# A change to a kernel

A Trainium2 kernel in Tile for eight cores. Each change is traced through the code before it is run; then its result is given, and at the end why.

## The inputs

From the reference program:

~~~python
kernel_name = 'mk_recurrent_d1_jaxref_r8_79795c'
~~~

The reference program's inputs, by name, type and shape, before any split over the cores:

~~~text
L0_attn_X: bfloat16 [8, 512, 128]
L0_attn_W_KQV: bfloat16 [384, 128]
L0_attn_W_O: bfloat16 [128, 128]
L0_ffn_norm_scale: bfloat16 [128]
L0_ffn_gate_w: bfloat16 [128, 8]
L0_ffn_gate_b: bfloat16 [8]
L0_ffn_mlp1_w: bfloat16 [8, 128, 512]
L0_ffn_mlp1_b: bfloat16 [8, 512]
L0_ffn_mlp2_w: bfloat16 [8, 256, 128]
L0_ffn_mlp2_b: bfloat16 [8, 128]
~~~

## The kernel

This version passes the check below.

~~~python
from contextlib import ExitStack
import numpy as np
import ml_dtypes
import concourse.bass as bass
from concourse import libnrt, mybir
BF = mybir.dt.bfloat16
F32 = mybir.dt.float32
ACT = mybir.ActivationFunctionType
ALU = mybir.AluOpType
ENG = mybir.EngineType
NH, DH, S, D, E = 16, 8, 512, 128, 8
ALPHA, LIMIT, EPS = 1.702, 7.0, 1e-5
WB_PARTS = ((0, 2), (2, 8))
SAFE_SCORE = 60.0
SILU_CAP = ALPHA * LIMIT / (1.0 + float(np.exp(-ALPHA * LIMIT)))
ORDER = (
    "lg:P rA:D xt:P gm0:P lm11:P xe:A qp2:P si0:A gm1:P la11:D qp1:P gm3:P qx2:D qx1:D si1:A kp1:P kp2:P gm6:P "
    "kx1:D qad:L lm00:P kx2:D lm01:P la00:D si3:A kad:L th:A si6:A gm5:P la01:D lm51:P rB:D la51:D qm2:L lm20:P "
    "la20:D qm3:L gm4:P si5:A gm7:P gq:D lm61:P la61:D lm31:P wtr:P la31:D km0:L si4:A gm2:P si7:A vm:P gk:L "
    "ga:L lm50:P S111:P km2:L wtc:D gmm:P la50:D bp:L si2:A lm71:P M111:P gr:D gt:P tl:A X111:A S511:P M511:P "
    "la71:D gf:D X511:A qm0:L lm60:P vc:D la60:D qm1:L if km1:L lm30:P S011:P V111:P S411:P V511:P lm70:P km3:L "
    "X011:A S611:P la30:D X411:A lm21:P S711:P M011:L V011:P X611:A M411:L X711:A mn0:D S211:P X211:A mn2:D "
    "mn6:D M611:L la70:D lm10:P wm0:D mm0:D M711:L S311:P X311:A V411:P V611:P S301:P V711:P mm6:D la21:D X301:A "
    "mn3:D mm2:D S310:P pr0:D mn7:D X310:A mm5:D lm40:P mn1:D M211:L S210:P se0:P M311:L la10:D S010:P V211:P "
    "wm6:D xa:P X210:A S110:P lm41:P X010:A S710:P sb:P mm3:D V010:P wm2:L V210:P pr2:L X110:A pr6:D S510:P "
    "M301:L V110:P mn5:D V311:P wm3:D mn4:D mm7:D wm7:L la41:D mm1:D wm1:D la40:D X710:A S410:P se2:P X510:A "
    "S610:P wm5:L V310:P X410:A V410:P S501:P pr3:D se6:P wm4:D X610:A S601:P V610:P pr1:D V710:P X501:A S001:P "
    "V510:P pr5:D X601:A S101:P X001:A se3:P S701:P se1:P X101:A S201:P M501:L on1:D V301:P mm4:D pr7:D M001:L "
    "X701:A S401:P M101:L V001:P M601:D V601:P V101:P X201:A M201:L M701:D V501:P se7:P V201:P V701:P X401:A "
    "M401:D V401:P se5:P pr4:D se4:P on0:D tp1:P tc1:D sp1:P ta1:A g21:D og1:D tp0:P tc0:D sp0:P ta0:A g20:D "
    "og0:D"
)
def input_shard_spec():
    return {"L0_attn_X": (("core_a", "core_b", "hbm"), None, None)}
def _tables():
    bf = ml_dtypes.bfloat16
    p = np.arange(128)
    inv = 1.0 / 10000.0 ** (2.0 * ((p % DH) // 2) / DH)
    ang = inv[:, None] * np.arange(S)[None, :]
    sgn = np.where(p % 2 == 0, -1.0, 1.0)[:, None]
    rot = np.concatenate([np.cos(ang), sgn * np.sin(ang)], axis=1).astype(bf)
    qpos = (2 * np.arange(64)[None, :] + np.arange(2)[:, None]).reshape(1, 128)
    causal = np.where(qpos < p[:, None], -1e30, 0.0)
    per_head = p[:, None] // DH == np.arange(NH)[None, :]
    idm = np.concatenate([np.eye(128), np.eye(128)[p ^ 1], causal, per_head, causal == 0.0], axis=1).astype(bf)
    iota = np.tile(np.arange(8, dtype=np.float32), (128, 1))
    hm = ((p[:, None] // DH) % 4 == np.arange(4)[None, :]).astype(np.float32)
    return rot, idm, np.concatenate([iota, hm], axis=1).astype(np.float32)
def bview(t, offset, dims):
    a = t[:] if not isinstance(t, bass.AP) else t
    return bass.AP(a.tensor, a.offset + offset, [list(a.ap[0])] + [list(d) for d in dims])
def kernel(tc, ins, outs):
    nc = tc.nc
    X = ins["L0_attn_X"]
    out = outs[0]
    rot_np, idm_np, io_np = _tables()
    rot_d = nc.inline_tensor(rot_np, name="tab_rot")
    idm_d = nc.inline_tensor(idm_np, name="tab_idm")
    io_d = nc.inline_tensor(io_np, name="tab_io")
    wt_d = nc.dram_tensor("wt_scratch", [8, S], BF)
    with (
        tc.sbuf_pool(name="sb", bufs=1) as sb,
        tc.sbuf_pool(name="wk", bufs=3) as wk,
        tc.psum_pool(name="ps", bufs=2) as ps,
        ExitStack() as late,
        tc.manual_schedule(engines={ENG.PE, ENG.Activation, ENG.DVE, ENG.Pool}),
    ):
        x = sb.tile([128, 4, D], BF, name="x")
        nc.sync.dma_start(out=x[:].rearrange("p (h j) d -> p h (j d)", h=2),
                          in_=X[0].rearrange("(h p j) d -> p h (j d)", h=2, j=2))
        idt = sb.tile([128, 384 + NH + 128], BF, name="idt")
        nc.scalar.dma_start(out=idt[:], in_=idm_d[:, :])
        ident = idt[:, 0:128]
        nsc = sb.tile([128, 1], BF, name="nsc")
        nc.gpsimd.dma_start(out=nsc[:], in_=ins["L0_ffn_norm_scale"][:].unsqueeze(1))
        gw = sb.tile([128, E], BF, name="gw")
        nc.gpsimd.dma_start(out=gw[:], in_=ins["L0_ffn_gate_w"][:, :])
        b1 = sb.tile([128, E, 4], BF, name="b1")
        nc.gpsimd.dma_start(out=b1[:], in_=ins["L0_ffn_mlp1_b"][:, :].rearrange("e (p k) -> p e k", k=4))
        gb = sb.tile([128, E], BF, name="gb")
        nc.gpsimd.dma_start(out=gb[:], in_=ins["L0_ffn_gate_b"][:].partition_broadcast(128))
        io = sb.tile([128, 12], F32, name="io")
        nc.gpsimd.dma_start(out=io[:], in_=io_d[:, :])
        b2r = sb.tile([8, D], BF, name="b2r")
        nc.gpsimd.dma_start(out=b2r[:], in_=ins["L0_ffn_mlp2_b"][:, :])
        w1 = sb.tile([128, E, 512], BF, name="w1")
        def load_w1(e0, e1):
            nc.sync.dma_start(out=w1[:, e0:e1, :], in_=ins["L0_ffn_mlp1_w"][e0:e1].rearrange("e d f -> d e f"))
        wkqv = sb.tile([128, 3, D], BF, name="wkqv")
        nc.sync.dma_start(out=wkqv[:], in_=ins["L0_attn_W_KQV"][:, :].rearrange("(c e) d -> e c d", e=128))
        load_w1(0, 2)
        wo = sb.tile([128, D], BF, name="wo")
        nc.sync.dma_start(out=wo[:], in_=ins["L0_attn_W_O"][:, :])
        rot = sb.tile([128, 2 * S], BF, name="rot")
        nc.sync.dma_start(out=rot[:], in_=rot_d[:, :])
        C, Sn = rot[:, 0:S], rot[:, S:2 * S]
        load_w1(2, 5)
        load_w1(5, 8)
        w2 = sb.tile([128, E, 2, D], BF, name="w2")
        nc.sync.dma_start(out=w2[:], in_=ins["L0_ffn_mlp2_w"][:, :, :].rearrange("e (p c) d -> p e c d", c=2))
        warm = sb.tile([128, 1], F32, name="warm")
        nc.vector.memset(warm[:], 1.0)
        nc.scalar.activation(warm[:], warm[:], ACT.Sqrt)
        dummy = sb.tile([128, S], BF, name="dummy")
        nc.vector.memset(dummy[:], 0.0)
        every = sb.tile([128, 2, 8, 2 * D], BF, name="every")
        ev_flat = every[:].rearrange("p h r c -> p (h r c)")
        nc.vector.memset(ev_flat[:, 0:2048], 0.0)
        nc.scalar.copy(ev_flat[:, 2048:4096].rearrange("p (k c) -> p k c", k=4),
                       dummy[:].unsqueeze(1).to_broadcast([128, 4, S]))
        wpad = sb.tile([128, 4, 128], BF, name="wpad")
        nc.gpsimd.memset(wpad[:], 0.0)
        fb = sb.tile([128, 4, D], BF, name="fb")
        nc.vector.memset(fb[:], 0.0)
        qm = sb.tile([128, 4, S], BF, name="qm")
        nc.vector.memset(qm[:], 0.0)
        NPZ = 8
        pzs = [sb.tile([128, 4, 256], BF, name=f"pz{i}") for i in range(NPZ)]
        b2p = sb.tile([128, D], BF, name="b2p")
        st = sb.tile([128, 4, 6], F32, name="st")
        mv = sb.tile([128, 4, 2], F32, name="mv")
        for t in range(4):
            nc.vector.bn_stats(st[:, t, :], x[:, t, :])
        for t in range(4):
            nc.vector.bn_aggr(mv[:, t, :], st[:, t, :])
        mean, var = mv[:, :, 0], mv[:, :, 1]
        ve = sb.tile([128, 2, 4], F32, name="ve")
        s8 = sb.tile([128, 2, 4], F32, name="s8")
        r8 = sb.tile([128, 2, 4], F32, name="r8")
        nm1 = sb.tile([128, 4], F32, name="nm1")
        nc.vector.tensor_scalar(ve[:, 0, :], var, EPS, None, ALU.add)
        nc.vector.tensor_scalar(ve[:, 1, :], var, 1.0 + EPS, EPS * EPS, ALU.mult, ALU.add)
        nc.scalar.activation(s8[:], ve[:], ACT.Sqrt)
        nc.scalar.activation(warm[:], warm[:], ACT.Silu)
        ns32 = sb.tile([128, 1], F32, name="ns32")
        nc.scalar.copy(ns32[:], nsc[:])
        nc.vector.reciprocal(r8[:], s8[:])
        r1 = r8[:, 0, :]
        xn = sb.tile([128, 4, D], BF, name="xn")
        zt = sb.tile([128, 4, D], BF, name="zt")
        for t in range(4):
            nc.vector.tensor_scalar(zt[:, t, :], x[:, t, :], mv[:, t, 0:1], r8[:, 1, t:t + 1], ALU.subtract, ALU.mult)
        nc.vector.scalar_tensor_tensor(nm1[:], mean, -1.0, r1, ALU.mult, ALU.mult)
        vx = sb.tile([128, 4, NH, DH + 1], BF, name="vx")
        nc.gpsimd.memset(vx[:], 1.0)
        for pz in pzs[:4]:
            nc.gpsimd.memset(pz[:, :, 0:64], 0.0)
        def xn_dve(t):
            nc.vector.tensor_scalar(xn[:, t, :], x[:, t, :], mv[:, t, 0:1], r1[:, t:t + 1], ALU.subtract, ALU.mult)
        xn_dve(0)
        for t in (2, 3):
            nc.gpsimd.tensor_scalar(xn[:, t, :], x[:, t, :], r1[:, t:t + 1], nm1[:, t:t + 1], ALU.mult, ALU.add)
        b1g = sb.tile([128, E, 2], F32, name="b1g")
        b1l = sb.tile([128, E, 2], F32, name="b1l")
        b1v = b1[:].rearrange("p e (c two) -> p e c two", two=2)
        nc.scalar.mul(b1g[:], b1v[:, :, :, 0], ALPHA)
        tT = sb.tile([128, S], BF, name="tT")
        xnT = sb.tile([128, S], BF, name="xnT")
        wT = sb.tile([128, 6, 128], BF, name="wT")
        wTp = sb.tile([128, S], BF, name="wTp")
        wB = sb.tile([128, E, S], BF, name="wB")
        sl = sb.tile([128, E, 2, S], BF, name="sl")
        kr = sb.tile([128, S], BF, name="kr")
        qr = sb.tile([128, S], BF, name="qr")
        kmh = sb.tile([128, 4, S], BF, name="kmh")
        def w1s(e, c, lin):
            return bview(w1, e * 512 + 2 * c + lin, [[4, 128]])
        gts = {}
        def glu_mm(e):
            g = gts[e] = ps.tile([128, 2, S], F32, tag="s", name="g")
            for c in range(2):
                nc.tensor.matmul(g[:, c, :], lhsT=w1s(e, c, 0), rhs=tT[:], start=True, stop=True)
        def silu(e):
            for c in range(2):
                nc.scalar.activation(sl[:, e, c, :], gts[e][:, c, :], ACT.Silu, scale=ALPHA, bias=b1g[:, e, c:c + 1])
        def silu_gate(e):
            glu_mm(e)
            silu(e)
        pl = late.enter_context(tc.psum_pool(name="pl", bufs=2, reuse_waits="tile"))
        early = late.enter_context(ExitStack())
        px = early.enter_context(tc.psum_pool(name="px", bufs=2))
        def mtile(shape, dt=F32):
            return px.tile(shape, dt, tag="x", name="x_p")
        def ltile(shape, dt=F32):
            return pl.tile(shape, dt, tag="l", name="l")
        pt = mtile([128, S])
        for _ in range(10):
            nc.tensor.matmul(pt[:], lhsT=dummy[:, 0:128], rhs=dummy[:], start=True, stop=True)
        pa = mtile([128, 4, 128])
        for c in range(2):
            nc.tensor.matmul(pa[:, 2 * c:2 * c + 2, :], lhsT=wkqv[:, c, :], rhs=idt[:, 0:256], start=True, stop=True)
        pb_ = ltile([128, 2, 128], BF)
        nc.tensor.transpose(pb_[:, 0, :], wkqv[:, 2, :], ident)
        nc.tensor.transpose(pb_[:, 1, :], wo[:], ident)
        nc.gpsimd.tensor_scalar(b1l[:], b1v[:, :, :, 1], 1.0, None, ALU.add)
        nc.scalar.copy(wT[:, 0:4, :], pa[:])
        nc.scalar.copy(wT[:, 4:6, :], pb_[:])
        for pz in pzs[4:]:
            nc.gpsimd.memset(pz[:, :, 0:64], 0.0)
        nc.gpsimd.memset(b2p[:], 0.0)
        pt = ltile([128, S], BF)
        for t in range(4):
            nc.tensor.transpose(pt[:, t * 128:(t + 1) * 128], zt[:, t, :], ident)
        nc.vector.tensor_scalar(tT[:], pt[:], ns32[:], None, ALU.mult)
        xn_dve(1)
        mine = sb.tile([128, 4, D], BF, name="mine")
        att = sb.tile([128, 4, D], BF, name="att")
        gate = sb.tile([128, 4, D], F32, name="gate")
        tz = sb.tile([128, 4, D], F32, name="tz")
        rsc = float(DH) ** -0.5
        lcs, scs, acts, pbs, sps, ops = {}, {}, {}, {}, {}, {}
        bank = {}
        eng_of = {"P": nc.tensor, "A": nc.scalar, "D": nc.vector, "L": nc.gpsimd}
        def copy(eng, dst, src):
            (eng.copy if eng is nc.scalar else eng.tensor_copy)(dst, src)
        lg = sb.tile([128, 4, E], F32, name="lg")
        mx = sb.tile([128, 4, 8], F32, name="mx")
        mi = sb.tile([128, 4, 8], mybir.dt.uint32, name="mi")
        dv = sb.tile([128, 4], F32, name="dv")
        pk = sb.tile([128, 2, 4], F32, name="pk")
        th_t = sb.tile([128, 4], F32, name="th")
        eqs = [sb.tile([128, 4, 8], F32, name=f"eq{k}") for k in range(2)]
        def lg_mm(eng):
            p = bank["lg"] = mtile([128, 4, E])
            for t in range(4):
                nc.tensor.matmul(p[:, t, :], lhsT=tT[:, t * 128:(t + 1) * 128], rhs=gw[:], start=True, stop=True)
        def rA(eng):
            nc.vector.tensor_tensor(lg[:], bank["lg"][:], gb[:].unsqueeze(1).to_broadcast([128, 4, E]), ALU.add)
            for t in range(4):
                nc.vector.max(mx[:, t, :], lg[:, t, :])
            for t in range(4):
                nc.vector.max_index(mi[:, t, :], mx[:, t, :], lg[:, t, :])
            nc.vector.tensor_tensor(dv[:], mx[:, :, 0], mx[:, :, 1], ALU.subtract)
        def th(eng):
            nc.scalar.activation(th_t[:], dv[:], ACT.Tanh, scale=0.5)
        def rB(eng):
            iob = io[:, 0:8].unsqueeze(1).to_broadcast([128, 4, 8])
            for k in range(2):
                nc.vector.tensor_tensor(eqs[k][:], iob, mi[:, :, k:k + 1].to_broadcast([128, 4, 8]), ALU.is_equal)
            for k in range(2):
                nc.vector.tensor_scalar(pk[:, k, :], th_t[:], (0.5 - k) / ALPHA, 0.5 / ALPHA, ALU.mult, ALU.add)
            for k in range(2):
                nc.vector.tensor_tensor(eqs[k][:], eqs[k][:], pk[:, k, :].unsqueeze(2).to_broadcast([128, 4, 8]), ALU.mult)
            nc.vector.tensor_tensor(wpad[:, :, 0:8], eqs[0][:], eqs[1][:], ALU.add)
        def wtr(eng):
            p = bank["wt"] = mtile([128, S], BF)
            for t in range(4):
                nc.tensor.transpose(p[:, t * 128:(t + 1) * 128], wpad[:, t, :], ident)
        def wtc(eng):
            nc.vector.tensor_copy(wTp[:], bank["wt"][:])
            nc.sync.dma_start(out=wt_d[:, :], in_=wTp[0:8, :])
            for lo, hi in WB_PARTS:
                nc.sync.dma_start(out=wB[:, lo:hi, :], in_=wt_d[lo:hi, :].partition_broadcast(128))
        def xt(eng):
            p = bank["xt"] = mtile([128, S])
            for t in range(4):
                nc.tensor.matmul(bview(p, (t // 2) * 256 + t % 2, [[2, 128]]), lhsT=xn[:, t, :], rhs=ident,
                                 start=True, stop=True, skip_group_check=True)
        def xe(eng):
            copy(eng, xnT[:], bank["xt"][:])
        rots = {}
        def rot_p(eng, n, i):
            p = bank[n, i] = ltile([128, S])
            nc.tensor.matmul(p[:], lhsT=wT[:, 2 * (n == "q") + i - 1, :], rhs=xnT[:], start=True, stop=True)
        def rot_x(eng, n, i):
            r = rots[n, i] = wk.tile([128, S], BF, name=f"rp{i}")
            nc.vector.tensor_tensor(r[:], bank[n, i][:], (C, Sn)[i - 1], ALU.mult)
        def rot_add(eng, n):
            eng.tensor_tensor((kr if n == "k" else qr)[:], rots[n, 1][:], rots[n, 2][:], ALU.add)
        def kmask(eng, j):
            mask = io[:, 8 + j:9 + j]
            if eng is nc.scalar:
                nc.scalar.mul(kmh[:, j, :], kr[:], mask)
            else:
                eng.tensor_scalar(kmh[:, j, :], kr[:], mask, 1.0, ALU.mult, ALU.mult)
        def qspread(eng, g):
            copy(eng, qm[32 * g:32 * g + 32, g, :], qr[32 * g:32 * g + 32, :])
        def vm(eng):
            p = bank["v"] = mtile([128, 4, D])
            for t in range(4):
                nc.tensor.matmul(p[:, t, :], lhsT=xnT[:, t * 128:(t + 1) * 128], rhs=wT[:, 4, :], start=True, stop=True)
        def vc(eng):
            copy(eng, vx[:, :, :, 0:DH], bank["v"][:].rearrange("p t (h d) -> p t h d", d=DH))
        py = []
        def ypool():
            if not py:
                early.close()
                py.append(late.enter_context(tc.psum_pool(name="py", bufs=1, reuse_waits="tile")))
            return py[0]
        def lm(eng, e, c):
            p = bank["l", e, c] = ltile([128, S])
            nc.tensor.matmul(p[:], lhsT=w1s(e, c, 1), rhs=tT[:], start=True, stop=True)
        def la(eng, e, c):
            if e not in lcs:
                lcs[e] = wk.tile([128, 2, S], BF, name="lc", bufs=8)
            lc, p = lcs[e], bank["l", e, c]
            if eng is nc.scalar:
                nc.scalar.activation(lc[:, c, :], p[:], ACT.Identity, bias=b1l[:, e, c:c + 1])
            else:
                nc.vector.tensor_tensor(lc[:, c, :], p[:], b1l[:, e, c:c + 1].to_broadcast([128, S]), ALU.add)
        def mn(eng, e):
            sc = scs[e] = wk.tile([128, 2, S], BF, name="sc", bufs=8)
            nc.vector.tensor_scalar(sc[:], sl[:, e], SILU_CAP, None, ALU.min)
        def mm_(eng, e):
            nc.vector.tensor_scalar(lcs[e][:], lcs[e][:], LIMIT + 1.0, 1.0 - LIMIT, ALU.min, ALU.max)
        def wm(eng, e):
            eng.tensor_tensor(scs[e][:], scs[e][:], wB[:, e, :].unsqueeze(1).to_broadcast([128, 2, S]), ALU.mult)
        def product(eng, e):
            act = acts[e] = wk.tile([128, 2, S], BF, name="act", bufs=8)
            eng.tensor_tensor(act[:], lcs[e][:], scs[e][:], ALU.mult)
        def second(eng, e):
            first = "y" not in bank
            if first:
                bank["y"] = ypool().tile([128, 4, D], F32, tag="y", name="y_p")
            y_p, act = bank["y"], acts[e]
            for t in range(4):
                for c in range(2):
                    nc.tensor.matmul(y_p[:, t, :], lhsT=act[:, c, t * 128:(t + 1) * 128], rhs=w2[:, e, c, :],
                                     start=first and t == 0 and c == 0, stop=False, skip_group_check=True)
        def bias_rows(eng):
            nc.gpsimd.tensor_scalar(b2p[0:8, :], b2r[:], ALPHA, None, ALU.mult)
        def second_bias(eng):
            for t in range(4):
                nc.tensor.matmul(bank["y"][:, t, :], lhsT=wTp[:, t * 128:(t + 1) * 128], rhs=b2p[:], start=False,
                                 stop=False, skip_group_check=True)
        def halves(half):
            return slice(2 * half, 2 * half + 2)
        def y_add(eng):
            for t in range(4):
                nc.tensor.matmul(bank["y"][:, t, :], lhsT=ident, rhs=xn[:, t, :], start=False, stop=False,
                                 skip_group_check=True)
        def z_tanh(eng, half):
            r = halves(half)
            nc.scalar.activation(tz[:, r, :], bank["y"][:, r, :], ACT.Tanh, scale=0.5)
        def z_gate(eng, half):
            r = halves(half)
            nc.vector.scalar_tensor_tensor(gate[:, r, :], tz[:, r, :], 1.0, bank["y"][:, r, :], ALU.add, ALU.mult)
        def heads(u):
            j, g = u // 2, 2 * (u % 2)
            return (4 * g + j, 4 * g + 4 + j)
        npz = [0]
        def scores(eng, u, half, diag):
            sp = sps[u, half, diag] = ps.tile([128, 2, S], F32, tag="s", name="sp")
            def mm(hh, h, kb, p0, n, off, jst, start):
                nc.tensor.matmul(bview(sp, hh * S + off, [[jst, 2], [1, n]]),
                                 lhsT=kmh[:, h % 4, kb * 128:(kb + 1) * 128],
                                 rhs=bview(qm, (h // 4) * S + 256 * half + 2 * p0, [[1, 2], [2, n]]),
                                 start=start, stop=True, skip_group_check=True)
            for hh, h in enumerate(heads(u)):
                if diag:
                    mm(hh, h, 2 * half, 0, 128, 128, 256, True)
                    mm(hh, h, 2 * half + 1, 64, 64, 64, 256, False)
                else:
                    mm(hh, h, 0, 0, 128, 0, 128, True)
                    mm(hh, h, 1, 0, 128, 256, 128, False)
        def exps(eng, u, half, diag):
            sp = sps[u, half, diag]
            if diag:
                pb = pzs[npz[0] % NPZ]
                npz[0] += 1
                nc.scalar.activation(pb[:, :, 64:256], bview(sp, 64, [[256, 4], [1, 192]]), ACT.Exp, scale=rsc)
            else:
                pb = wk.tile([128, 2, S], BF, name="pb", bufs=8)
                nc.scalar.activation(pb[:], sp[:], ACT.Exp, scale=rsc)
            pbs[u, half, diag] = pb
        def causal(eng, u, half, diag):
            if eng is nc.tensor:
                for hh in range(2):
                    nc.tensor.matmul(bview(sps[u, half, diag], hh * S + 64, [[64, 2], [256, 2], [1, 64]]), lhsT=ident,
                                     rhs=bview(idt, 256, [[0, 2], [64, 2], [1, 64]]),
                                     start=False, stop=True, skip_group_check=True)
            elif eng is nc.vector:
                v = bview(pbs[u, half, diag], 64, [[512, 2], [256, 2], [64, 2], [1, 64]])
                nc.vector.tensor_tensor(v, v, bview(idt, 384 + NH, [[0, 2], [64, 2], [0, 2], [1, 64]]), ALU.mult)
            else:
                v = bview(pbs[u, half, diag], 64, [[512, 2], [256, 2], [64, 2], [1, 64]])
                nc.gpsimd.affine_select(out=v, in_=v, pattern=[[0, 2], [1, 2], [0, 2], [2, 64]], base=0,
                                        channel_multiplier=-1, compare_op=ALU.is_ge, fill=0.0)
        def values(eng, u, half, diag):
            first = half not in ops
            if first:
                ops[half] = ypool().tile([128, 2, NH, DH + 1], F32, tag="o", name="o_p")
            o_p, pb = ops[half], pbs[u, half, diag]
            for hh, h in enumerate(heads(u)):
                for j in range(2):
                    if diag:
                        blocks = [(2 * half, 256 * j + 128), (2 * half + 1, 256 * j)]
                    else:
                        blocks = [(0, 128 * j), (1, 256 + 128 * j)]
                    for kb, off in blocks:
                        nc.tensor.matmul(o_p[:, j, h, :], lhsT=bview(pb, hh * S + off, [[1, 128]]),
                                         rhs=vx[:, kb, h, :], start=first, stop=False, skip_group_check=True)
                        first = False
        flag = sb.tile([128, 1], mybir.dt.int32, name="flag")
        sq = {}
        def square(eng, n):
            t, src = sb.tile([128, S], BF, name="sq" + n), kr if n == "k" else qr
            if eng is nc.scalar:
                nc.scalar.activation(t[:], src[:], ACT.Square)
            else:
                eng.tensor_tensor(t[:], src[:], src[:], ALU.mult)
            sq[n] = t
        def square_sum(eng):
            sq["s"] = sb.tile([128, S], BF, name="sqs")
            eng.tensor_tensor(sq["s"][:], sq["k"][:], sq["q"][:], ALU.add)
        nmax = sb.tile([NH, 1], BF, name="nmax")
        def norms(eng):
            p = bank["n"] = ltile([NH, S])
            nc.tensor.matmul(p[:], lhsT=idt[:, 384:400], rhs=sq["s"][:], start=True, stop=True)
        def norm_max(eng):
            nc.vector.tensor_reduce(nmax[:], bank["n"][:], axis=mybir.AxisListType.X, op=ALU.max)
        def bound(eng):
            p = bank["b"] = ltile([128, NH])
            nc.tensor.matmul(p[:], lhsT=nmax[:].to_broadcast([NH, 128]), rhs=idt[0:NH, 0:NH], start=True, stop=True)
        def set_flag(eng):
            mb = sb.tile([128, 1], F32, name="mb")
            nc.vector.tensor_reduce(mb[:], bank["b"][:], axis=mybir.AxisListType.X, op=ALU.max)
            nc.vector.tensor_scalar(flag[:], mb[:], SAFE_SCORE * float(DH) ** 0.5, None, ALU.is_gt)
        def exact_softmax():
            v = nc.values_load(flag[0:1, 0:1], engines=[ENG.PE, ENG.Activation, ENG.DVE, ENG.Pool, ENG.SP],
                               min_val=0, max_val=1)
            qv = qm[:].rearrange("p g (h q j) -> p g h j q", h=2, j=2)
            with tc.If(v != 0):
                with tc.For_i(0, 4, 1) as g:
                    with tc.For_i(0, 4, 1) as j:
                        for t in range(4):
                            s_p = ltile([128, S])
                            nc.tensor.matmul(s_p[:], rhs=kmh[:, bass.ds(j, 1), :], start=True, stop=True,
                                             lhsT=qv[:, bass.ds(g, 1), t // 2, t % 2, :].rearrange("p g q -> p (g q)"))
                            sc = wk.tile([128, S], F32, name="xs", bufs=1)
                            nc.vector.tensor_scalar(sc[:], s_p[:], rsc, None, ALU.mult)
                            nc.gpsimd.affine_select(out=sc[:], in_=sc[:], pattern=[[-1, S]],
                                                    base=256 * (t // 2) + t % 2, channel_multiplier=2,
                                                    compare_op=ALU.is_ge, fill=-1e30)
                            nm = wk.tile([128, 1], F32, name="xm", bufs=1)
                            nc.vector.tensor_reduce(nm[:], sc[:], axis=mybir.AxisListType.X, op=ALU.max, negate=True)
                            pe = wk.tile([128, S], BF, name="xp", bufs=1)
                            nc.scalar.activation(pe[:], sc[:], ACT.Exp, bias=nm[:])
                            pt_p = ltile([128, S], BF)
                            for kb in range(4):
                                nc.tensor.transpose(pt_p[:, kb * 128:(kb + 1) * 128],
                                                    pe[:, kb * 128:(kb + 1) * 128], ident)
                            pT = wk.tile([128, S], BF, name="xt", bufs=1)
                            nc.vector.tensor_copy(pT[:], pt_p[:])
                            r_p = ltile([128, DH + 1])
                            for kb in range(4):
                                nc.tensor.matmul(r_p[:], lhsT=pT[:, kb * 128:(kb + 1) * 128],
                                                 rhs=vx[:, kb, bass.ds(g * 4 + j, 1), :], start=kb == 0, stop=kb == 3)
                            rx = wk.tile([128, 1], F32, name="xr", bufs=1)
                            nc.vector.reciprocal(rx[:], r_p[:, DH:DH + 1])
                            nc.vector.tensor_scalar(fb[:, t, bass.ds(g * 32 + j * 8, DH)], r_p[:, 0:DH], rx[:], None,
                                                    ALU.mult)
        def out_norm(eng, half):
            o_p = ops[half]
            rc = wk.tile([128, 2, NH], F32, name="rc")
            nc.vector.reciprocal(rc[:], o_p[:, :, :, DH])
            a = att[:, halves(half), :].rearrange("p t (h d) -> p t h d", d=DH)
            for t in range(2):
                nc.vector.tensor_tensor(a[:, t], o_p[:, t, :, 0:DH],
                                        rc[:, t, :].unsqueeze(2).to_broadcast([128, NH, DH]), ALU.mult)
            i32 = mybir.dt.int32
            nc.vector.copy_predicated(att[:, halves(half), :].rearrange("p t d -> p (t d)").bitcast(i32),
                                      flag[:].to_broadcast([128, D]),
                                      fb[:, halves(half), :].rearrange("p t d -> p (t d)").bitcast(i32))
        aTs = {}
        def out_tr(eng, half):
            p = bank["at", half] = ltile([128, 2, 128], BF)
            for t in range(2):
                nc.tensor.transpose(p[:, t, :], att[:, 2 * half + t, :], ident)
        def out_tc(eng, half):
            aTs[half] = wk.tile([128, 2, 128], BF, name="aT")
            nc.vector.tensor_copy(aTs[half][:], bank["at", half][:])
        def out_mm(eng, half):
            p = bank["sp", half] = ltile([128, 2, D])
            for t in range(2):
                nc.tensor.matmul(p[:, t, :], lhsT=aTs[half][:, t, :], rhs=wT[:, 5, :], start=True, stop=True)
        def out_gate(eng, half):
            r = halves(half)
            sg = wk.tile([128, 2, D], F32, name="sg")
            nc.vector.tensor_tensor(sg[:], bank["sp", half][:], gate[:, r, :], ALU.mult)
            nc.vector.scalar_tensor_tensor(mine[:, r, :], sg[:], 0.5, x[:, r, :], ALU.mult, ALU.add)
        tasks = {"lg": (lg_mm,), "rA": (rA,), "th": (th,), "rB": (rB,), "wtr": (wtr,), "wtc": (wtc,),
                 "xt": (xt,), "xe": (xe,), "vm": (vm,), "vc": (vc,), "sb": (second_bias,), "bp": (bias_rows,), "xa": (y_add,),
                 "tl": (lambda eng: nc.scalar.activation(warm[:], warm[:], ACT.Exp),),
                 "gk": (square, "k"), "gq": (square, "q"), "ga": (square_sum,), "gmm": (norms,), "gr": (norm_max,), "gt": (bound,),
                 "gf": (set_flag,)}
        for n in "kq":
            tasks[n + "ad"] = (rot_add, n)
            for i in (1, 2):
                tasks[f"{n}p{i}"] = (rot_p, n, i)
                tasks[f"{n}x{i}"] = (rot_x, n, i)
        for i in range(4):
            tasks[f"km{i}"] = (kmask, i)
            tasks[f"qm{i}"] = (qspread, i)
        for e in range(E):
            tasks[f"gm{e}"] = (lambda eng, e: glu_mm(e), e)
            tasks[f"si{e}"] = (lambda eng, e: silu(e), e)
            for c in range(2):
                tasks[f"lm{e}{c}"] = (lm, e, c)
                tasks[f"la{e}{c}"] = (la, e, c)
            for n, fn in (("mn", mn), ("mm", mm_), ("wm", wm), ("pr", product), ("se", second)):
                tasks[f"{n}{e}"] = (fn, e)
            for half, diag in ((1, 1), (1, 0), (0, 1)):
                for n, fn in (("S", scores), ("X", exps), ("M", causal), ("V", values)):
                    tasks[f"{n}{e}{half}{diag}"] = (fn, e, half, diag)
        for n, fn in (("on", out_norm), ("tp", out_tr), ("tc", out_tc), ("sp", out_mm), ("og", out_gate),
                      ("ta", z_tanh), ("g2", z_gate)):
            for half in (0, 1):
                tasks[f"{n}{half}"] = (fn, half)
        for item in ORDER.split():
            if item == "if":
                exact_softmax()
            else:
                name, eng = item.split(":")
                fn, *a = tasks[name]
                fn(eng_of[eng], *a)
        outv = out[:, :, :].rearrange("b (h p j) d -> p h b (j d)", h=2, j=2)
        with tc.collective(replica_groups=[list(range(8))], shared_outs=[every[:]], sems=2) as cc:
            for half in (1, 0):
                sem = cc.sems[half]
                part = mine[:, 2 * half:2 * half + 2, :].rearrange("p j d -> p (j d)")
                for arm in tc.SwitchCoreId([ENG.Pool], n=128):
                    rank = arm.logical % 8
                    phys = [libnrt.logical_to_physical_core_id(arm.logical - rank + r, 0) for r in range(8)]
                    masks = [libnrt.get_dma_mask_from_physical(p, phys[0]) for p in phys]
                    if rank:
                        cc.remote_dma(every[:, half, rank, :], part, remote_sem=sem,
                                      pid=phys[0] % 8, routing_id=arm.pa.rid, dma_engine_mask=masks[rank])
                    else:
                        cc.wait_entry_barrier(synchronizes=[])
                        cc.wait_inc(sem, sum(bin(m).count("1") for m in masks[1:]), acquire=[every[:, half, 1:8, :]])
                nc.sync.dma_start(out=outv[:, half, 0, :], in_=part)
                nc.sync.dma_start(out=outv[:, half, 1:8, :], in_=every[:, half, 1:8, :])
~~~

## The check

Each version is built for the chip and then run in the instruction-level simulator with its race detector on. The run must end, and the outputs must be finite and agree with the reference within bounds. A version can fail by a data race, a semaphore race, a deadlock, NaN or inf, wrong values, a read of memory that it has not written, or a refusal by the build. The simulator fills memory that was never written with NaN and refuses most reads of bytes that still belong to an earlier tile. Tile gives a tile its slot at its first write; tiles of one tag take their slots in the order in which the code first writes them, while other ready work may be reordered; a deadlock over slots is found when the kernel is built.

## Change 1, to the kernel above

~~~diff
--- before.py
+++ after.py
@@ -14,20 +14,20 @@
 SAFE_SCORE = 60.0
 SILU_CAP = ALPHA * LIMIT / (1.0 + float(np.exp(-ALPHA * LIMIT)))
 ORDER = (
-    "lg:P rA:D xt:P gm0:P lm11:P xe:A qp2:P si0:A gm1:P la11:D qp1:P gm3:P qx2:D qx1:D si1:A kp1:P kp2:P gm6:P "
-    "kx1:D qad:L lm00:P kx2:D lm01:P la00:D si3:A kad:L th:A si6:A gm5:P la01:D lm51:P rB:D la51:D qm2:L lm20:P "
-    "la20:D qm3:L gm4:P si5:A gm7:P gq:D lm61:P la61:D lm31:P wtr:P la31:D km0:L si4:A gm2:P si7:A vm:P gk:L "
-    "ga:L lm50:P S111:P km2:L wtc:D gmm:P la50:D bp:L si2:A lm71:P M111:P gr:D gt:P tl:A X111:A S511:P M511:P "
-    "la71:D gf:D X511:A qm0:L lm60:P vc:D la60:D qm1:L if km1:L lm30:P S011:P V111:P S411:P V511:P lm70:P km3:L "
-    "X011:A S611:P la30:D X411:A lm21:P S711:P M011:L V011:P X611:A M411:L X711:A mn0:D S211:P X211:A mn2:D "
-    "mn6:D M611:L la70:D lm10:P wm0:D mm0:D M711:L S311:P X311:A V411:P V611:P S301:P V711:P mm6:D la21:D X301:A "
-    "mn3:D mm2:D S310:P pr0:D mn7:D X310:A mm5:D lm40:P mn1:D M211:L S210:P se0:P M311:L la10:D S010:P V211:P "
-    "wm6:D xa:P X210:A S110:P lm41:P X010:A S710:P sb:P mm3:D V010:P wm2:L V210:P pr2:L X110:A pr6:D S510:P "
-    "M301:L V110:P mn5:D V311:P wm3:D mn4:D mm7:D wm7:L la41:D mm1:D wm1:D la40:D X710:A S410:P se2:P X510:A "
-    "S610:P wm5:L V310:P X410:A V410:P S501:P pr3:D se6:P wm4:D X610:A S601:P V610:P pr1:D V710:P X501:A S001:P "
-    "V510:P pr5:D X601:A S101:P X001:A se3:P S701:P se1:P X101:A S201:P M501:L on1:D V301:P mm4:D pr7:D M001:L "
-    "X701:A S401:P M101:L V001:P M601:D V601:P V101:P X201:A M201:L M701:D V501:P se7:P V201:P V701:P X401:A "
-    "M401:D V401:P se5:P pr4:D se4:P on0:D tp1:P tc1:D sp1:P ta1:A g21:D og1:D tp0:P tc0:D sp0:P ta0:A g20:D "
+    "lg:P rA:D lm11:P lm01:P xt:P la11:A gm0:P xe:A qp2:P gm3:P th:A la01:D rB:D qp1:P si0:A si3:A gm2:P qx2:D "
+    "kp1:P qx1:D qad:L kx1:D qm3:L vm:P kp2:P kx2:D si2:A gm7:P lm61:P lm40:P gm4:P la61:D kad:L lm21:P si7:A "
+    "gm5:P la40:D km0:L lm20:P la21:D qm0:D wtr:P si4:A lm70:P la20:D gm1:P la70:D lm30:P wtc:D lm50:P si5:A "
+    "gm6:P si1:A si6:A tl:A la30:D lm71:P qm1:L S011:P la50:D lm51:P la71:D M011:P la51:D X011:A lm00:P km1:L "
+    "S211:P gq:L gk:L lm60:P M211:P X211:A ga:L la00:D gmm:P qm2:L la60:D lm10:P vc:D S311:P mn0:D X311:A gr:D "
+    "V011:P S111:P km3:L X111:A la10:D V211:P mm0:D gt:P km2:L S411:P X411:A lm31:P gf:D wm0:L S711:P X711:A "
+    "la31:D if S610:P X610:A S010:P lm41:P M411:L pr0:D se0:P X010:A S210:P xa:P mn6:D X210:A M111:L M711:L "
+    "V711:P S110:P mn7:D bp:L V010:P V411:P mn1:D mm3:D S710:P mn5:D mn3:D sb:P X110:A wm7:D V111:P mm7:D X710:A "
+    "mn2:D S510:P V110:P X510:A M311:L V311:P wm3:D S611:P wm6:L X611:A pr7:D mm6:D pr3:D se7:P S511:P V510:P "
+    "la41:D S310:P wm2:D mm2:D pr6:L se3:P mm1:D X511:A S410:P V610:P mm5:D V710:P X310:A mn4:D M511:L pr2:L "
+    "M611:L wm5:D mm4:D V511:P wm1:D wm4:D pr4:L S301:P X410:A V310:P X301:A M301:D V210:P S001:P V410:P S201:P "
+    "se6:P X001:A S701:P se2:P X201:A S501:P pr5:D V611:P X701:A S601:P X501:A se5:P pr1:D X601:A M701:D S101:P "
+    "se4:P M201:D S401:P on1:D tp1:P se1:P X101:A V301:P M101:D X401:A V701:P M501:L M001:D tc1:D V001:P ta1:A "
+    "g21:D V101:P sp1:P og1:D M601:L V601:P M401:L V401:P ta0:A V501:P V201:P on0:D g20:D tp0:P tc0:D sp0:P "
     "og0:D"
 )
 def input_shard_spec():
@@ -142,7 +142,7 @@
             nc.vector.tensor_scalar(zt[:, t, :], x[:, t, :], mv[:, t, 0:1], r8[:, 1, t:t + 1], ALU.subtract, ALU.mult)
         nc.vector.scalar_tensor_tensor(nm1[:], mean, -1.0, r1, ALU.mult, ALU.mult)
         vx = sb.tile([128, 4, NH, DH + 1], BF, name="vx")
-        nc.gpsimd.memset(vx[:], 1.0)
+        nc.gpsimd.memset(vx[:], 2.0)
         for pz in pzs[:4]:
             nc.gpsimd.memset(pz[:, :, 0:64], 0.0)
         def xn_dve(t):
@@ -455,9 +455,7 @@
             rc = wk.tile([128, 2, NH], F32, name="rc")
             nc.vector.reciprocal(rc[:], o_p[:, :, :, DH])
             a = att[:, halves(half), :].rearrange("p t (h d) -> p t h d", d=DH)
-            for t in range(2):
-                nc.vector.tensor_tensor(a[:, t], o_p[:, t, :, 0:DH],
-                                        rc[:, t, :].unsqueeze(2).to_broadcast([128, NH, DH]), ALU.mult)
+            nc.vector.tensor_tensor(a, o_p[:, :, :, 0:DH], rc[:].unsqueeze(3).to_broadcast([128, 2, NH, DH]), ALU.mult)
             i32 = mybir.dt.int32
             nc.vector.copy_predicated(att[:, halves(half), :].rearrange("p t d -> p (t d)").bitcast(i32),
                                       flag[:].to_broadcast([128, D]),
@@ -478,7 +476,11 @@
             r = halves(half)
             sg = wk.tile([128, 2, D], F32, name="sg")
             nc.vector.tensor_tensor(sg[:], bank["sp", half][:], gate[:, r, :], ALU.mult)
-            nc.vector.scalar_tensor_tensor(mine[:, r, :], sg[:], 0.5, x[:, r, :], ALU.mult, ALU.add)
+            if half:
+                nc.vector.tensor_tensor(mine[:, r, :], sg[:], x[:, r, :], ALU.add)
+            else:
+                nc.vector.tensor_tensor(mine[:, 1, :], sg[:, 1, :], x[:, 1, :], ALU.add)
+                nc.gpsimd.tensor_tensor(mine[:, 0, :], sg[:, 0, :], x[:, 0, :], ALU.add)
         tasks = {"lg": (lg_mm,), "rA": (rA,), "th": (th,), "rB": (rB,), "wtr": (wtr,), "wtc": (wtc,),
                  "xt": (xt,), "xe": (xe,), "vm": (vm,), "vc": (vc,), "sb": (second_bias,), "bp": (bias_rows,), "xa": (y_add,),
                  "tl": (lambda eng: nc.scalar.activation(warm[:], warm[:], ACT.Exp),),
~~~

### Trace

1. Hunks in order.
 - `ORDER` is rewritten. It moves the first writes of PSUM tags "s", "l", "x", "o" and "y", the reuse of `pzs[npz % 8]`, the engines of several tasks (`la11:A`, `qm0:D`, `wm0:L`, `gq:L`, `pr6:L`), and the place of `if`.
 - `memset(vx, 2.0)` changes column `DH` of `vx`.
 - `out_norm` turns two multiplies into one over [128, 2, 16, 8].
 - `out_gate` drops the factor 0.5. For half 0 it splits the add between DVE (`mine[:, 1]`) and Pool (`mine[:, 0]`).

2. Arithmetic of the 2.0. `vc` writes only `vx[:, :, :, 0:DH]`, so column 8 stays 2.0, which is exact in bf16. The row sum in `o_p[..., DH]` doubles, `rc` halves, and `att` holds half the softmax result. `out_mm` is linear, so `sg` carries the 0.5 and `sg + x` equals the old `0.5*sg + x`. Does the fallback agree? It multiplies by the same `vx[:, kb, ...]` and divides by `r_p[:, DH:DH + 1]`, so `fb` is halved too and `copy_predicated` mixes equal scales. Halving is exact in floating point, and gate and bias terms do not pass through `vx`.

3. `out_norm` shapes. `a` has free dims 2, 16, 8 with strides 128, 8, 1; `o_p` has strides 144, 9, 1; `rc.unsqueeze(3)` broadcasts to the same shape. That is three free dims. The DVE arm of `causal` already passes four free dims to `tensor_tensor`, as in the old `M601:D`. One PSUM input only, so the rule on PSUM inputs holds.

4. Tag "x", two slots: `pt`, `pa`, `lg`, `xt`, `vm`, `wtr`. `vm` follows `rA`, which frees `lg`; `wtr` follows `xe`, which frees `xt`. `early.close()` runs at the first `values` or `second`, now `V011`. The last reads, `wtc` and `vc`, both stand before `V011`, so no px tile is touched after its pool closes.

5. Tag "l", two slots. After `pb_` and `pt`, the sequence is lm11, lm01, qp2 (after la11), qp1 (after la01), kp1 (after qx2), kp2 (after qx1), lm61 (kx1), lm40 (kx2), lm21 (la61), lm20 (la40), lm70 (la21), lm30 (la20), lm50 (la70), lm71 (la30), lm51 (la50), lm00 (la71), lm60 (la51), gmm (la00), lm10 (la60), gt (gr), lm31 (la10). At `if`, gt has been read by gf and lm31 by la31, so both slots are free for `s_p`, `pt_p`, `r_p`. Then lm41 (read by la41), tp1, sp1 (after la41 and tc1), tp0, sp0 (after og1). Every reuse follows the reader that frees it.

6. Tag "s", two slots: gm0, gm3, gm2 (si0), gm7 (si3), gm4 (si2), gm5 (si7), gm1 (si4), gm6 (si5), S011 (si1), S211 (si6), S311 (X011), S111 (X211), S411 (X311), S711 (X111), S610 (X411), S010 (X711), S210 (X610), S110 (X010), S710 (X210), S510 (X110), S611 (X710), S511 (X510), S310 (X611), S410 (X511), S301 (X310), S001 (X410), S201 (X301), S701 (X001), S501 (X201), S601 (X701), S101 (X501), S401 (X601). Each named read precedes its reuse in the string, so no wait points forward and no cycle can form over slots.

7. Can a reused `pz` be overwritten before its values are read? The diagonal exps run 0: X011, 1: X211, 2: X311, 3: X111, 4: X411, 5: X711, 6: X611, 7: X511, then 8: X301, 9: X001, 10: X201, 11: X701, 12: X501, 13: X601, 14: X101, 15: X401. X301 needs V011 before it, X001 V211, X201 V311, X701 V111, X501 V411, X601 V711, X101 V611, X401 V511. All eight stand earlier; the closest is V611, still ahead of X101. Non-diagonal `pb` has eight tiles over `bufs=8`.

8. Causal masks. M011 and M211 on `P` stand between S and X, as the PSUM form needs. All others are `D` or `L`, after X and before V: M111 before V111, M511 before V511, M611 before V611, M401 before V401, M601 before V601. All sixteen appear.

9. Operands of the scores. Pair u uses `kmh` column u//2 and `qm` groups 2(u%2) and the next. S011 follows km0, qm0, qm1; S211 follows km1; S311 follows qm2 and qm3; S411 follows km2; S711 follows km3. `kad` precedes km0, and `qad` precedes qm3. The fallback reads all `kmh`, `qm`, `vx` and `flag`, and all are written before `if`.

10. Tags "o" and "y", one slot each. All sixteen half-1 values precede `on1` (V611 last), and V301, the first of half 0, follows `on1`. `se0` opens `y`, with `xa` and `sb` after it; `se1` is the last and precedes `ta1`. These tiles now stay open across `if`. The loop writes only "l" banks, and on trn2 `first_mm` clears bits of its own bank only, per the Trainium skill's PSUM page, so the open sums survive.

11. MLP chain. mm0 follows la00 and la01; mm1 follows la11 and la10; mm3 follows la31; mm4 follows la41. Each wm follows its mn and `wtc`, each pr follows both, each se follows its pr: pr6:L after wm6:L and mm6; pr4:L after wm4 and mm4; pr1 after wm1 and mm1. `bp` precedes `sb`. All eight of each are present.

12. Engine moves. The `L` tasks touch only SBUF, so the ban on GpSimd access to PSUM holds. `la11:A` takes the existing `ACT.Identity` arm, reading PSUM with a [128, 1] bias; Identity is a filler function in every table set by the ScalarE page. It adds `b1l`, as the DVE form does.

13. Split `out_gate`. `mine[:, 0]` and `mine[:, 1]` are disjoint, and with half 0 `halves` gives 0:2, so both rows are covered. Pool reads `sg` and `x`, both SBUF. Could the Pool-issued `remote_dma` of half 0 read rows that other Q7 cores have not finished? Pool program order alone would not protect it. `part` covers both rows through a tracked tile, so the dependencies on DVE and Pool are Tile's to turn into waits. The collective's inner code is not printed.

14. Weighing. The order keeps every producer ahead of its consumer and every slot freed in time, and the scale change cancels on both softmax paths. The riskiest new access is the remote send of `mine[:, 0]` written by Pool, closed by `part = mine[:, 2 * half:2 * half + 2, :]` naming those bytes as a tracked read. The next is the `pz` reuse at X101, closed by V611 standing before it. The forecast is a pass.

Verdict before the run: it passes the check (chance of passing: 86 in 100).

### Result

The version passed the check.

## Why change 1 passed

A near version deadlocked:

~~~text
concourse.bass_interp.DeadlockException: Deadlock detected!
Tile l_476 (needed by I-451, BassTileConditionalBlock from kernel.py::423) is waiting for a slot of tag 'l' (without tag= or offset=, a tile's tag is its name) of pool 'pl' (bufs=2); all of that tag's slots are held by l_432, l_434.
If the tiles on a line above must be live at the same time, raise bufs= for their tag or give some of them another tag.
Core 0, ins I-580, InstTensorTensor from kernel.py::300 deadlocked waiting for instruction I-451, BassTileConditionalBlock from kernel.py::423 to start in instruction I-580
[cut]
~~~

From that version to this one:

~~~diff
--- before.py
+++ after.py
@@ -15,18 +15,18 @@
 SILU_CAP = ALPHA * LIMIT / (1.0 + float(np.exp(-ALPHA * LIMIT)))
 ORDER = (
-    "lg:P rA:D lm00:P gm1:P xt:P lm10:P la00:A gm0:P xe:D kp1:P la10:D kp2:P si1:A gm2:P th:A kx1:D kx2:D kad:L "
-    "si0:A mn1:D lm21:P gm4:P si2:A si4:A la21:D qp1:P qx1:D qp2:P qx2:D gm6:P si6:A gk:L rB:D qad:L gq:L vm:P "
-    "lm41:P lm30:P la41:D gm5:P wtr:P la30:D gm3:P wtc:D si5:A qm0:L lm40:P lm01:P la40:D km1:L gm7:P ga:D gmm:P "
-    "la01:D lm71:P si3:A qm1:L S211:P si7:A km3:L gr:D qm3:L lm60:P tl:A la71:D la60:D M211:P X211:A gt:P gf:D "
-    "vc:D qm2:L S611:P M611:P X611:A lm11:P lm20:P km2:L if la11:D S511:P X511:A wm1:L S711:P V611:P lm50:P "
-    "km0:D X711:A M711:L V211:P S111:P la20:D X111:A M111:L lm61:P la50:D mn0:D la61:D S311:P mm1:D lm70:P "
-    "S610:P V711:P X311:A S011:P M311:L X610:A X011:A la70:D mm6:D lm51:P V111:P mn3:D pr1:L mn5:D bp:L mm2:D "
-    "mn2:D wm2:D mn7:D pr2:D V311:P mm0:D S411:P lm31:P wm0:D S110:P V610:P X411:A M511:L M411:L S310:P M011:L "
-    "se1:P mn4:D la31:D X110:A S710:P pr0:L V511:P mm7:D V110:P X310:A S510:P V310:P mn6:D wm7:D V011:P wm3:D "
-    "wm5:D X710:A S410:P V710:P X510:A mm4:D V411:P S101:P se2:P X410:A X101:A S301:P pr7:L mm3:D la51:D V510:P "
-    "mm5:D pr5:D S201:P X301:A se0:P S210:P xa:P X201:A wm6:D S010:P se7:P V410:P X210:A pr3:L S701:P M101:D "
-    "V210:P X010:A S001:P X701:A se3:P S601:P X001:A M201:D X601:A M301:D V010:P pr6:D S401:P se6:P S501:P sb:P "
-    "on1:D V301:P M601:D X401:A wm4:L M701:L V201:P V701:P V101:P V601:P M401:D V401:P M001:D X501:A M501:D "
-    "V001:P V501:P pr4:D se5:P se4:P on0:D ta1:A tp1:P tc1:D tp0:P sp1:P g21:D og1:D ta0:A tc0:D sp0:P g20:D "
+    "lg:P rA:D lm11:P lm01:P xt:P la11:A gm0:P xe:A qp2:P gm3:P th:A la01:D rB:D qp1:P si0:A si3:A gm2:P qx2:D "
+    "kp1:P qx1:D qad:L kx1:D qm3:L vm:P kp2:P kx2:D si2:A gm7:P lm61:P lm40:P gm4:P la61:D kad:L lm21:P si7:A "
+    "gm5:P la40:D km0:L lm20:P la21:D qm0:D wtr:P si4:A lm70:P la20:D gm1:P la70:D lm30:P wtc:D lm50:P si5:A "
+    "gm6:P si1:A si6:A tl:A la30:D lm71:P qm1:L S011:P la50:D lm51:P la71:D M011:P la51:D X011:A lm00:P km1:L "
+    "S211:P gq:L gk:L lm60:P M211:P X211:A ga:L la00:D gmm:P qm2:L la60:D lm10:P vc:D S311:P mn0:D X311:A gr:D "
+    "V011:P S111:P km3:L X111:A la10:D V211:P mm0:D gt:P km2:L S411:P X411:A lm31:P gf:D wm0:L S711:P X711:A "
+    "la31:D if S610:P X610:A S010:P lm41:P M411:L pr0:D se0:P X010:A S210:P xa:P mn6:D X210:A M111:L M711:L "
+    "V711:P S110:P mn7:D bp:L V010:P V411:P mn1:D mm3:D S710:P mn5:D mn3:D sb:P X110:A wm7:D V111:P mm7:D X710:A "
+    "mn2:D S510:P V110:P X510:A M311:L V311:P wm3:D S611:P wm6:L X611:A pr7:D mm6:D pr3:D se7:P S511:P V510:P "
+    "la41:D S310:P wm2:D mm2:D pr6:L se3:P mm1:D X511:A S410:P V610:P mm5:D V710:P X310:A mn4:D M511:L pr2:L "
+    "M611:L wm5:D mm4:D V511:P wm1:D wm4:D pr4:L S301:P X410:A V310:P X301:A M301:D V210:P S001:P V410:P S201:P "
+    "se6:P X001:A S701:P se2:P X201:A S501:P pr5:D V611:P X701:A S601:P X501:A se5:P pr1:D X601:A M701:D S101:P "
+    "se4:P M201:D S401:P on1:D tp1:P se1:P X101:A V301:P M101:D X401:A V701:P M501:L M001:D tc1:D V001:P ta1:A "
+    "g21:D V101:P sp1:P og1:D M601:L V601:P M401:L V401:P ta0:A V501:P V201:P on0:D g20:D tp0:P tc0:D sp0:P "
     "og0:D"
 )
~~~

The place most likely to break is `if`. `exact_softmax` takes `s_p`, `pt_p` and `r_p` from `ltile`, the same tag "l" of pool `pl` with `bufs=2`, so every "l" tile still unread when the block is reached costs it a slot.

In this version the text before the block reads `la10:D`, then `gf:D`, then `la31:D if`. The last three "l" tiles there are `lm10`, `gt` and `lm31`. Their readers `la10`, `gf` and `la31` all stand before `if`, so both slots come free and the block can start.

The near version has `lm11:P lm20:P km2:L if la11:D`, with `la20:D` later still. Both slots hold `lm` results whose readers come after the block. The message says the block's tile `l_476` waits while `l_432` and `l_434` hold all slots; these are `lm11` and `lm20`, the only "l" tiles written before `if` whose readers stand after it. I-580, an InstTensorTensor, waits for the block to start; line 300 is the DVE add of `la`, and the first such task after the block is `la11:D`. The block needs the slots and the readers need the block, so the wait is a cycle.

The rule comes from the message and from the kernel's `tc.manual_schedule`: the conditional block needs its slots before it starts, and work placed after it on an engine listed there waits for it.

On a chip. No chip run of this version is shown, and a pass in the simulator leaves that open.

The trace in hindsight. Step 5 decided it: it walked tag "l" and found `gt` read by `gf` and `lm31` by `la31` before `if`, with `la10` earlier still. Step 6's "no wait points forward" for tag "s" also holds on recount.

Step 10 is false in "These tiles now stay open across `if`": only the half-1 `o_p` is open there, first written by `V011`; `y_p` is first written by `se0`, after `if`.

Step 13 rested on the collective's unprinted code. The pass settles in the simulator the split `mine` send and the `pzs` reuse; step 14 ranked these as riskiest and left the slots at `if` out.

To carry over. When tasks are reordered around a conditional block that draws tiles from a pool tag shared with the outside code, check that enough tiles of that tag have their readers before the block, counting slots against `bufs`.
